# A change to a kernel

A Trainium2 kernel in raw Bass. Each change is traced through the code before it is run; then its result is given, and at the end why.

## The kernel

This version passes the check below. Parts that the changes do not touch are left out, as marked.

~~~python
import math
from contextlib import ExitStack
import numpy as np
import concourse.bass as bass
from concourse import mybir
F32 = mybir.dt.float32
BF16 = mybir.dt.bfloat16
I32 = mybir.dt.int32
ALU = mybir.AluOpType
ACT = mybir.ActivationFunctionType
AX = mybir.AxisListType
P = 128
T = 2048
E = 256
KT = E // P
NT = T // P
CH = 512
NC = T // CH
TPC = CH // P
H = 16
D0 = E // H
HP = H // KT
HID = 1024
HT = HID // P
# ... lines 25 to 28 left out
F_BANK, T_BANK = 4, 6
# ... lines 30 to 36 left out
class Steps:
# ... lines 38 to 45 left out
    def link(self, ins):
        self.mark(ins)
        self.sync()
def constants():
    f = np.float32
    c = {}
    i = np.arange(P)
    c["ident"] = np.eye(P, dtype=f)
    freq = (f(1.0 / 1024.0) ** np.linspace(0.0, 1.0, D0 // 4, dtype=f)).astype(f)
    freq = np.concatenate([freq, np.zeros(D0 // 4, f)])
    th = np.arange(T, dtype=f)[:, None] * freq[None, :]
    cos, sin = np.cos(th).astype(f), np.sin(th).astype(f)
    rope = np.stack([np.concatenate([cos, cos], 1), np.concatenate([sin, -sin], 1)])
    c["rope0"] = np.ascontiguousarray(rope.reshape(2, NT, P, D0).transpose(2, 0, 1, 3))
    start = 2.0 ** (-2.0 ** (-(math.log2(H) - 3)))
    slopes = np.array([start * start ** h for h in range(H)], dtype=f)
    r = np.exp(-slopes.astype(np.float64)).astype(f).astype(np.float64)
    diff = i[None, :] - i[:, None]
    c["dmask"] = np.where(diff[:, None, :] >= 0, r[None, :, None] ** np.maximum(diff, 0)[:, None, :], 0.0).astype(f)
    c["kdecay"] = (r[None, :] ** (P - 1.0 - i[:, None])).astype(f)
    heads = (np.arange(E) // D0).reshape(KT, P).T
    c["qdecay"] = (r[heads][:, :, None] ** (i[None, None, :] + 1.0)).astype(f)
    c["chunkdecay"] = (r[heads] ** float(P)).astype(f)
    c["headmask"] = (i[:, None] // D0 == np.arange(HP)[None, :]).astype(f)
    c["blockdiag"] = (i[:, None] // D0 == i[None, :] // D0).astype(f)
    neg = f(-1e30)
    c["mask_q"] = np.where(i[None, :] <= i[:, None], f(0), neg)
    c["mask_k"] = np.where(i[:, None] <= i[None, :], f(0), neg)
    ahead = i[None, :] - i[:, None] % WIN3
    seen = (ahead > 0) & (ahead <= WIN3)
    begun = seen & ((i[:, None] >= WIN3) | (i[None, :] >= WIN3))
    c["mask_w"] = np.where(np.stack([begun, seen], 1), f(0), neg).astype(f)
    h = np.ones((1, 1), f)
    while h.shape[0] < P:
        h = np.block([[h, h], [h, -h]])
# ... lines 81 to 88 stand in the diff
    rope = np.stack([np.concatenate([cos, cos], 1), np.concatenate([-sin, sin], 1)])
    c["rope3"] = np.ascontiguousarray(rope.reshape(2, NT, P, 64).transpose(2, 0, 1, 3))
    return c
def setup(nc, ctx):
# ... lines 93 to 101 left out
    k.X = sb("X", [P, NT, E])
    k.XT = sb("XT", [P, KT, T])
    k.ident = sb("ident", [P, P])
    k.identb = sb("identb", [P, P], BF16)
# ... lines 106 to 112 left out
    k.arena = sb("arena", [P, 43520])
    k.PS = ctx.enter_context(nc.psum_tensor("PS", [P, 8, CH], F32))
# ... lines 115 to 117 left out
    def view(off, shape, dt=F32):
# ... lines 119 to 121 left out
        per = 4 if dt in (F32, I32) else 2
        words = n * per // 4
# ... lines 124 to 142 left out
def tail_act(k, act, n, c, bank=T_BANK):
    act.wait_ge(k.tr_done, n + 1)
    act.activation(k.XT[:, :, CH * c:CH * (c + 1)], k.PS[:, bank:bank + 2, :], ACT.Copy).then_inc(k.xt_done, 1)
# ... lines 146 to 148 left out
def tail_sum(k, dve, n, c, row_scale=None, bank=F_BANK):
    dve.wait_ge(k.f_ready, n + 1)
    F = k.PS[:, bank:bank + 2, :].rearrange("p b (j e) -> p (b j) e", e=E)
    X = k.X[:, TPC * c:TPC * (c + 1), :]
    if row_scale is None:
        dve.tensor_tensor(k.R[:, :, :], F, X, ALU.add).then_inc(k.r_done, 1)
# ... lines 155 to 159 left out
def tail_stats(k, dve, st, n):
    dve.wait_ge(k.r_done, n + 1)
    for j in range(TPC):
        last = dve.bn_stats(k.stats[:, j, :], k.R[:, j, :])
    st.link(last)
    for j in range(TPC):
        last = dve.bn_aggr(k.mv[:, j, :], k.stats[:, j, :])
    st.link(last)
    dve.tensor_scalar(k.ve[:, :], k.mv[:, :, 1], LN_EPS, None, ALU.add).then_inc(k.ve_done, 1)
def tail_norm(k, dve, n, c):
    X = k.X[:, TPC * c:TPC * (c + 1), :]
    dve.wait_ge(k.rstd_done, n + 1)
    for j in range(TPC):
        last = dve.tensor_scalar(X[:, j, :], k.R[:, j, :], k.mv[:, j, 0:1], k.rstd[:, j:j + 1],
                                 ALU.subtract, ALU.mult)
    last.then_inc(k.xn_done, 1)
def tail_dve(k, dve, st, n, c, row_scale=None, bank=F_BANK):
# ... lines 177 to 184 left out
    def take(shape, dt=F32):
        nonlocal o
        n = 1
        for s in shape[1:]:
            n *= s
        ap = v(o, shape, dt)
        o += n * (4 if dt == F32 else 2) // 4
        return ap
# ... lines 193 to 202 left out
    a.wo = take([P, KT, E])
# ... lines 204 to 223 left out
    a.qb, a.sc, a.at = s("l0_q_blocks"), s("l0_scores"), s("l0_scores_decayed")
# ... lines 225 to 228 left out
def l0_sp(k, sp, I):
# ... lines 230 to 239 left out
    for dst, src in loads:
        sp.dma_start(dst, src).then_inc(a.ld, 16)
    a.nld = 16 * len(loads)
L0_LOADS = 16 * 13
def l0_pe(k, pe):
    a, PS = k.l0, k.PS
# ... lines 246 to 280 left out
    def scores(t):
        pe.wait_ge(a.qb, t + 1)
        for u in range(4):
            n = 4 * t + u
            if n >= 4:
                pe.wait_ge(a.at, n - 3)
            last = pe.matmul(PS[:, u, :], a.KTr[:, t, u // 2, :],
                             a.QB[:, t % 2, u // 2, 4 * (u % 2):4 * (u % 2) + 4, :], start=True, stop=True)
            last.then_inc(a.sc, 1)
# ... lines 290 to 292 left out
    def out(t):
# ... lines 294 to 300 left out
        for kt in range(KT):
            pe.matmul(O[:, kt, :], a.KV[:, kt, :], a.QD[:, t, kt, :], start=True, stop=False)
            pe.wait_ge(a.at, 4 * t + 2 * kt + 2)
# ... lines 304 to 339 left out
def l0_act(k, act, st):
    a, PS = k.l0, k.PS
# ... lines 342 to 344 left out
    for t in range(NT):
# ... lines 346 to 349 left out
        act.activation(a.VM[:, t, :, 1, D0:2 * D0], v4[:, :, 1, :], ACT.Copy).then_inc(a.v_ev, 1)
        act.wait_ge(a.qkT, t + 1)
        act.activation(a.QT[:, t, :, :], PS[:, 4 + t % 2, 0:E].rearrange("p (h i) -> p h i", h=KT), ACT.Copy)
        act.activation(a.KTr[:, t, :, :], PS[:, 4 + t % 2, E:2 * E].rearrange("p (h i) -> p h i", h=KT),
                       ACT.Copy).then_inc(a.kT_ev, 1)
    for t in range(NT):
        act.wait_ge(a.o, t + 1)
        O = PS[:, 4 + t % 2, 0:E].rearrange("p (h i) -> p h i", h=KT)
        act.activation(a.QT[:, t, :, :], O, ACT.Copy).then_inc(a.o_ev, 1)
# ... lines 359 to 363 left out
def l0_pool(k, pool, st):
# ... lines 365 to 371 left out
    for t in range(NT):
# ... lines 373 to 376 left out
        pool.tensor_tensor(a.QK[:, t % 2, :], a.QK[:, t % 2, :], a.T1[:, t % 2, :], ALU.add).then_inc(a.y, 1)
        pool.wait_ge(a.y, t + 1)
        pool.tensor_tensor(a.KD[:, t, :].rearrange("p (h d) -> p h d", h=H),
                           a.QK[:, t % 2, E:2 * E].rearrange("p (h d) -> p h d", h=H),
                           bc(a.kdecay, 2, D0), ALU.mult).then_inc(a.kd, 1)
    for t in range(NT):
        pool.wait_ge(a.kT_ev, t + 1)
        if t >= 2:
            pool.wait_ge(a.sc, 4 * (t - 1))
# ... lines 386 to 392 left out
def l0_dve(k, dve, st):
    a, PS = k.l0, k.PS
    dve.wait_ge(a.ld, L0_LOADS)
    for kt in range(KT):
        last = dve.tensor_scalar(a.wo[:, kt, :], a.wo[:, kt, :], a.rmsw[:, kt:kt + 1], None, ALU.mult)
# ... lines 398 to 402 left out
    for t in range(NT):
# ... lines 404 to 413 left out
        dve.tensor_tensor(q[:, :, half:D0], x[:, :, 0:half], bc(sin[:, half:D0], 1, 2 * H), ALU.mult).then_inc(a.rot, 1)
# ... lines 415 to 418 left out
    def decay_scores(t):
        for u in range(4):
            dve.wait_ge(a.sc, 4 * t + u + 1)
            if t >= 2 and u == 0:
                dve.wait_ge(a.o, t - 1)
            dve.tensor_tensor(a.AT[:, t % 2, 4 * u:4 * u + 4, :], PS[:, u, :].rearrange("p (h i) -> p h i", h=4),
                              a.dmask[:, 4 * u:4 * u + 4, :], ALU.mult).then_inc(a.at, 1)
# ... lines 426 to 438 left out
    dve.tensor_scalar(a.rs, PS[:, 7, 0:NT], 1.0 / E, 1e-5, ALU.mult, ALU.add).then_inc(a.rs_v, 1)
    dve.wait_ge(a.rs_p, 1)
    for c in range(NC):
        tail_dve(k, dve, st, c, c, row_scale=a.rs)
# ... lines 443 to 451 left out
def f_tile(k, j, bank=F_BANK):
    return k.PS[:, bank + j // 2, E * (j % 2):E * (j % 2) + E]
def add_bias(k, pool, s, bias, sem):
    for c in range(NC):
        pool.wait_ge(k.tr_done, NC * s + c + 1)
        X = k.X[:, TPC * c:TPC * (c + 1), :]
        pool.tensor_tensor(X, X, bc(bias, 1, TPC), ALU.add).then_inc(sem, 1)
# ... lines 459 to 473 left out
def l0f_pe(k, pe):
# ... lines 475 to 477 left out
        last = pe.matmul(k.PS[:, 0, 0:E], k.ones[:, :], a.abs[:, kt, :], start=kt == 0, stop=kt == KT - 1)
    last.then_inc(a.sum, 1)
    pe.wait_ge(a.bwd, 1)
    def main(c):
        pe.wait_ge(k.xt_done, NC + c + 1)
        for j in range(TPC):
            t = TPC * c + j
            for kt in range(KT):
                last = pe.matmul(f_tile(k, j), k.XT[:, kt, P * t:P * (t + 1)], a.bw[:, kt, :],
# ... lines 487 to 503 left out
def l0f_dve(k, dve, st):
    a = k.l0f
    dve.wait_ge(a.ld, 32)
    st.link(dve.tensor_scalar(a.bw, a.w, 0.0, 2.0, ALU.is_ge, ALU.mult))
    st.link(dve.tensor_scalar(a.bw, a.bw, -1.0, None, ALU.add))
    dve.wait_ge(a.sum, 1)
    st.link(dve.tensor_scalar(a.alpha, k.PS[:, 0, 0:E], 1.0 / E, None, ALU.mult))
    st.link(dve.tensor_tensor(a.bw, a.bw, bc(a.alpha, 1, KT), ALU.mult))
    st.link(dve.tensor_tensor(a.bw, a.bw, a.w, ALU.subtract))
    dve.tensor_tensor(a.bw, a.bw, a.w, ALU.add).then_inc(a.bwd, 1)
    for c in range(NC):
        dve.wait_ge(a.biased, c + 1)
        tail_dve(k, dve, st, NC + c, c)
PARTS = 6
SROWS = PARTS * D0
# ... lines 519 to 531 stand in the diff
        self.blocks = []
        self.units = []
        self.last_unit = []
        for i in range(NI1):
            c, g = i // 4, i % 4
            for j in range(TPC * (c + 1)):
# ... lines 538 to 554 stand in the diff
        self.units_at, self.mt_at, self.den_at, self.rdt_at, self.out_at, self.turn_at, self.sum_at = {}, {}, {}, {}, {}, {}, {}
        done = 0
        for n in self.steps:
            upto = self.units_by(n)
            self.units_at[n] = range(done, upto)
            done = upto
        for i in range(NI1):
            self.mt_at[self.first[i] - 4] = i
            if i < NI1 - 2:
                self.den_at[self.first[i + 1] + 1] = i
            self.rdt_at[self.first[i + 1] + 3] = i
        self.den_at[self.nb] = NI1 - 2
        self.den_at[self.nb + 1] = NI1 - 1
        self.rdt_at[self.nb + 2] = self.rdt_at.pop(self.first[NI1 - 1] + 3)
# ... lines 569 to 576 left out
        for n in self.steps:
# ... lines 578 to 586 left out
            if 0 <= n + 1 < self.nb:
                for r in range(G1):
# ... lines 589 to 593 left out
    def units_by(self, n):
        for i in range(NI1):
            end = self.first[i] - AHEAD1
            if n <= end:
                if i == 0:
                    return self.last_unit[0] + 1
                begin = self.first[i - 1] - AHEAD1
                size = self.last_unit[i] - self.last_unit[i - 1]
                return self.last_unit[i - 1] + 1 + size * (n - begin) // (end - begin)
        return len(self.units)
P1 = Plan1()
PREP1_AT = {-7: 2, -5: 3}
def l1_alloc(k):
# ... lines 607 to 609 left out
    def take(shape, dt=F32):
        nonlocal o
        n = 1
        for s in shape[1:]:
            n *= s
        ap = v(o, shape, dt)
        o += n * (4 if dt == F32 else 2) // 4
# ... lines 617 to 628 stand in the diff
    a.wo = take([P, H // 4, E])
    a.bias = take([P, E])
    a.mq = take([P, P])
    a.mk = take([P, P])
    a.mqb = take([P, P], BF16)
    a.mkb = take([P, P], BF16)
    a.denrow = take([P, G1])
# ... lines 636 to 653 stand in the diff
    a.rx, a.an, a.biased = s("l1_sum_inverse_spread"), s("l1_heads_normed"), s("l1_x_biased")
L1_LOADS = 16 * 8
def l1_sp(k, sp, I):
    a = k.l1
    sp.wait_ge(k.xt_done, 2 * NC)
    w = lambda n: I[n].rearrange("(t p) e -> p t e", p=P)
    for dst, src in [(a.w[:, :, 0:E], w("L1_attn_Wq")), (a.w[:, :, E:QK1], w("L1_attn_Wk")),
# ... lines 661 to 680 stand in the diff
        if i >= 1:
# ... lines 682 to 697 stand in the diff
    b = 4 * min(c, 1)
    if c == 0:
        pe.wait_ge(a.ld, L1_LOADS)
        pe.wait_ge(k.xt_done, 2 * NC + 1)
    else:
        pe.wait_ge(k.xt_done, 3 * NC)
    if c >= 2:
        pe.wait_ge(a.res, c)
# ... lines 706 to 710 left out
    if c >= 2:
        pe.wait_ge(a.ev, 2 * c)
    for j in range(TPC):
        t = TPC * c + j
        for kt in range(KT):
            last = pe.matmul(PS[:, b + 3, D0 * t:D0 * (t + 1)], k.XT[:, kt, P * t:P * (t + 1)], a.w[:, kt, QK1:],
                             start=kt == 0, stop=kt == KT - 1)
    last.then_inc(a.prj, 1)
def l1_high(k, act, c):
# ... lines 720 to 752 stand in the diff
        pe.wait_ge(a.mp, i + 1)
        if x >= 3:
            pe.wait_ge(a.e2, x - 2)
        for t in range(TPC):
            last = pe.transpose(PSb[0:MROWS * G1, 4 + x % 3, P * t:P * (t + 1)],
                                a.Mp[:, i % 2, t, :, :].rearrange("p a h -> p (a h)"), k.identb[:, :])
        last.then_inc(a.s2, 1)
    def score(n, r):
        i, j, lo = P1.blocks[n]
        c, g = i // 4, i % 4
# ... lines 763 to 768 stand in the diff
        rows = SROWS + MROWS
        last = pe.matmul(PS[:, b, lo:CH], a.KS[0:rows, P * j:P * (j + 1)], a.QS[0:rows, G1 * g + r, CH * c + lo:CH * (c + 1)],
                         start=True, stop=j < TPC * c)
        if j >= TPC * c:
            last = pe.matmul(PS[:, b, lo:lo + P], k.identb[:, :], a.mkb, start=False, stop=True)
        last.then_inc(a.s2, 1)
    def value(n):
# ... lines 776 to 779 left out
        pe.wait_ge(a.e2, P1.score_ring[n, G1 - 1] + 1)
        for r in range(G1):
# ... lines 782 to 784 left out
    def sums(i):
        x = P1.den_ring[i]
        pe.wait_ge(a.ot, i + 1)
        if i >= NI1 - 2:
            b = T1_BANK + i - (NI1 - 2)
            pe.wait_ge(k.xt_done, 4 * NC - 1)
        else:
            b = 2 * (x % 2)
            if x >= 2:
                pe.wait_ge(a.m1, x - 1)
        for t in range(TPC):
            last = pe.matmul(PS[:, b, G1 * t:G1 * (t + 1)], a.OT[:, i % 2, P * t:P * (t + 1)], a.denrow, start=True, stop=True)
# ... lines 797 to 806 left out
    def out(c, j):
        t = TPC * c + j
        if j == 0:
            pe.wait_ge(a.an, 4 * (c + 1))
            pe.wait_ge(k.r_done, NC * 2 + c)
        if t == 0:
# ... lines 813 to 819 stand in the diff
        units = list(P1.units_at[n])
        half = (len(units) + 1) // 2
        scored = 0 <= n + 1 < P1.nb
        if n in P1.mt_at:
            if n < 0:
                pe.wait_ge(a.res, NC)
                pe.wait_ge(a.ev, 2 * NC)
# ... lines 827 to 829 left out
        for u in units[:half]:
# ... lines 831 to 837 left out
        for u in units[half:]:
# ... lines 839 to 854 left out
def l1_act(k, act, st):
    a, PS = k.l1, k.PS
    PSb = PS[:, :, :].bitcast(BF16)
    act.wait_ge(a.z, 1)
    def split(c):
        if c >= 1:
            l1_high(k, act, c)
        act.wait_ge(a.prj, 2 * c + 2)
# ... lines 863 to 869 stand in the diff
        if i >= 2:
            act.wait_ge(a.mrow, 16 * (i - 1))
        act.activation(a.MT[0:MROWS * G1, i % 2, :], PSb[0:MROWS * G1, 4 + x % 3, 0:CH], ACT.Copy).then_inc(a.e2, 1)
# ... lines 873 to 880 stand in the diff
            x = P1.score_ring[n, r]
            act.wait_ge(a.s2, x + 1)
            act.activation(a.PB[:, n % 3, r, lo:CH], PS[:, 4 + x % 3, lo:CH], ACT.Exp, scale=D0 ** -0.5).then_inc(a.e2, 1)
    def values_out(i):
        act.wait_ge(a.pv, P1.first[i + 1])
        if i >= 2:
            act.wait_ge(a.an, i - 1)
        act.activation(a.OT[:, i % 2, :], PS[:, 7, :], ACT.Copy).then_inc(a.ot, 1)
    def inverse_out(i):
        x = P1.rdt_ring[i]
        act.wait_ge(a.s2, x + 1)
        act.activation(a.RD[:, i % 2, :], PS[:, 4 + x % 3, :], ACT.Copy).then_inc(a.e2, 1)
    split(0)
    split(1)
    for n in P1.steps:
        if n in PREP1_AT:
            split(PREP1_AT[n])
        if n in P1.mt_at:
            maxima_rows(P1.mt_at[n])
        if 0 <= n + 1 < P1.nb:
            exps(n + 1)
        if n + 1 in P1.first[1:]:
            values_out(P1.first.index(n + 1) - 1)
# ... lines 904 to 908 left out
def l1_pool(k, pool, st):
    a = k.l1
    pool.memset(a.VX[:, :, D0:D0 + 1], 1.0)
    st.link(pool.memset(a.VX[:, :, D0 + 1:32], 0.0))
    pool.memset(a.wo, 0.0).then_inc(a.z, 1)
    pool.wait_ge(a.ld, L1_LOADS)
    pool.tensor_copy(a.mqb, a.mq).then_inc(a.z, 1)
# ... lines 916 to 925 stand in the diff
        part = lambda p: a.Mp[:, i % 2, :, p, :]
        st.link(pool.tensor_copy(part(0), nm))
        st.link(pool.tensor_tensor(a.Mr, nm, part(0), ALU.subtract))
        st.link(pool.tensor_copy(part(1), a.Mr))
        pool.tensor_tensor(part(2), a.Mr, part(1), ALU.subtract).then_inc(a.mp, 1)
    def spread(i):
        pool.wait_ge(a.m1, P1.den_ring[i] + 1)
        if i >= 2:
            pool.wait_ge(a.s2, P1.rdt_ring[i - 2] + 1)
        pool.tensor_copy(a.RX[:, i % 2, :, :, :], bc(a.RT[:, i % 2, :, :], 3, 32)).then_inc(a.rx, 1)
    def normed(i):
# ... lines 937 to 945 stand in the diff
        if n in P1.den_at:
            spread(P1.den_at[n])
        if n in P1.rdt_at:
            normed(P1.rdt_at[n])
        if n in P1.sum_at:
            tail_pool(k, pool, st, 2 * NC + P1.sum_at[n])
# ... lines 952 to 990 stand in the diff
        b = 2 * (x % 2) if i < NI1 - 2 else T1_BANK + i - (NI1 - 2)
        if i >= 2:
            dve.wait_ge(a.rx, i - 1)
        dve.reciprocal(a.RT[:, i % 2, :, :], PS[:, b, 0:TPC * G1].rearrange("p (t r) -> p t r", t=TPC)).then_inc(a.m1, 1)
    split(0)
    split(1)
# ... lines 997 to 1003 stand in the diff
        if n in P1.den_at:
            inverse(P1.den_at[n])
        if n in P1.sum_at:
            c = P1.sum_at[n]
            dve.wait_ge(a.biased, c + 1)
            tail_dve(k, dve, st, 2 * NC + c, c, bank=F1_BANK)
    dve.wait_ge(a.biased, NC)
    tail_dve(k, dve, st, 3 * NC - 1, NC - 1, bank=F1_BANK)
def glu_alloc(k, a, name, o):
    a.h = k.view(o, [P, 2, HT, CH])
    a.sil = k.view(o + 2 * HT * CH, [P, 2, CH])
# ... lines 1015 to 1017 left out
def glu_pe(k, pe, a, s, down_ready):
    PS = k.PS
    def up(c):
        pe.wait_ge(k.xt_done, NC * s + c + 1)
        for it in range(HT):
            n = HT * c + it
# ... lines 1024 to 1035 left out
    def main(c):
        if c + 1 < NC:
            up(c + 1)
        else:
            pe.wait_ge(a.h_s, HT * NC)
        if c == 0:
            down_ready()
        for j in range(TPC):
            for it in range(HT):
                last = pe.matmul(f_tile(k, j), a.h[:, c % 2, it, P * j:P * (j + 1)], a.down[:, it, :],
                                 start=it == 0, stop=it == HT - 1)
# ... lines 1047 to 1049 left out
def glu_act(k, act, a, s):
    for c in range(NC):
        for it in range(HT):
            n = HT * c + it
# ... lines 1054 to 1061 left out
def glu_dve(k, dve, st, a, s):
    def hidden(c):
        for it in range(HT):
            n = HT * c + it
# ... lines 1066 to 1071 left out
    for c in range(NC):
        if c + 1 < NC:
            hidden(c + 1)
        tail_dve(k, dve, st, NC * s + c, c)
# ... lines 1076 to 1092 stand in the diff
    a.bfd_s = k.sem("l1f_bfd_s")
    a.hmm = k.sem("l1f_hmm")
    a.hev = k.sem("l1f_hev")
    a.w = k.sem("l1f_w")
    a.wd = k.sem("l1f_wd")
    a.su_s = k.sem("l1f_su_s")
def l1f_sp(k, sp, I):
# ... lines 1100 to 1102 left out
    for dst, src in [(a.raw[:, 0, :, :], r(I["L1_ffn_W_up"])), (a.raw[:, 1, :, :], r(I["L1_ffn_W_gate"])),
                     (a.rawd, r(I["L1_ffn_W_down"])),
                     (a.sc, I["L1_ffn_Wscale_ug"].rearrange("(a i) -> a i", a=2).partition_broadcast(P)),
                     (a.scd, I["L1_ffn_Wscale_dp"].partition_broadcast(P)), (a.su, I["L1_ffn_SU_ug"]),
                     (a.sud, I["L1_ffn_SU_dp"]), (a.had, I["hadamard"])]:
        sp.dma_start(dst, src).then_inc(a.ld, 16)
def l1f_pe(k, pe):
    a, PS = k.l1f, k.PS
    pe.wait_ge(a.ld, 16 * 8)
    for m in range(2):
        pe.wait_ge(a.bf_s, m + 1)
        for n in range(4):
# ... lines 1115 to 1117 left out
            pe.matmul(PS[:, n, :], a.had, a.bf[:, m, n // 2, CH * (n % 2):CH * (n % 2) + CH],
                      start=True, stop=True).then_inc(a.hmm, 1)
    pe.wait_ge(a.bfd_s, 1)
    for n in range(4):
        pe.wait_ge(a.hev, 4 + n + 1)
        pe.matmul(PS[:, n, :], a.had, a.bfd[:, 2 * n:2 * n + 2, :], start=True, stop=True).then_inc(a.hmm, 1)
# ... lines 1124 to 1127 left out
def l1f_pool(k, pool, st):
# ... lines 1129 to 1131 left out
    src, dst = a.rawd, a.bfd
    for m in (4, 2, 1):
# ... lines 1134 to 1140 left out
        src, dst = dst, src
# ... lines 1142 to 1144 left out
def l1f_dve(k, dve, st):
    a, PS = k.l1f, k.PS
    dve.wait_ge(a.ld, 16 * 8)
    for m in range(2):
        dve.tensor_tensor(a.bf[:, m, 0, :], a.raw[:, m, 0, :], a.raw[:, m, 1, :], ALU.add)
        dve.tensor_tensor(a.bf[:, m, 1, :], a.raw[:, m, 0, :], a.raw[:, m, 1, :], ALU.subtract).then_inc(a.bf_s, 1)
    dve.tensor_scalar(a.su, a.su, 1.0 / math.sqrt(E), None, ALU.mult)
    st.link(dve.tensor_scalar(a.sud, a.sud, 1.0 / math.sqrt(HID), None, ALU.mult))
    for m, w in enumerate((a.up, a.gate)):
        for n in range(4):
            dve.wait_ge(a.hmm, 4 * m + n + 1)
            cols = slice(CH * (n % 2), CH * (n % 2) + CH)
# ... lines 1157 to 1168 left out
    def take(shape, dt=F32):
        nonlocal o
        n = 1
        for s in shape[1:]:
            n *= s
        ap = k.view(o, shape, dt)
        o += n
        return ap
# ... lines 1177 to 1202 left out
def l2_sp(k, sp, I):
# ... lines 1204 to 1206 left out
    for dst, src in [(a.wu, r(I["L2_attn_Wu"])), (a.wv, r(I["L2_attn_Wv"])), (a.wg1, r(I["L2_attn_Wg1"])),
# ... lines 1208 to 1210 left out
        sp.dma_start(dst, src).then_inc(a.ld, 16)
def l2_pe(k, pe):
    a, PS = k.l2, k.PS
    pe.wait_ge(a.ld, 16 * 10)
    def front(c):
        pe.wait_ge(k.xt_done, NC * 4 + c + 1)
        X = lambda kt: k.XT[:, kt, CH * c:CH * (c + 1)]
# ... lines 1218 to 1254 left out
    a, PS = k.l2, k.PS
# ... lines 1256 to 1281 left out
def l2_dve(k, dve, st):
    a, PS = k.l2, k.PS
    dve.wait_ge(a.ld, 16 * 10)
    def front(c):
        for r in range(KT):
# ... lines 1287 to 1290 left out
            dve.scalar_tensor_tensor(a.UG, PS[:, 2, :], a.bu[:, r:r + 1], g, ALU.add, ALU.mult).then_inc(a.u_s, 1)
# ... lines 1292 to 1295 left out
            dve.scalar_tensor_tensor(a.VG, PS[:, 3, :], a.bv[:, r:r + 1], g, ALU.add, ALU.mult).then_inc(a.v_s, 1)
# ... lines 1297 to 1326 left out
    a.sc = v(5 * n, [P, 2, n], BF16)
# ... lines 1328 to 1337 left out
    a.down = a.q[:, 1, :].rearrange("p (t e) -> p t e", t=HT)
# ... lines 1339 to 1351 left out
def l2f_sp(k, sp, I):
# ... lines 1353 to 1356 left out
    sp.dma_start(a.w[:, 1, :].rearrange("p (t e) -> p t e", t=HT), r(I["L2_ffn_W_proj"])).then_inc(a.ld, 16)
    sp.wait_ge(k.xt_done, NC * 6)
    sp.dma_start(a.g64, I["group64"]).then_inc(a.ld, 16)
def l2f_pe(k, pe):
    a, PS = k.l2f, k.PS
# ... lines 1362 to 1380 left out
    def main(c):
        if c + 1 < NC:
            up(c + 1)
        else:
            pe.wait_ge(a.h_s, HT * NC)
# ... lines 1386 to 1400 left out
def l2f_act(k, act, st):
    a = k.l2f
    act.wait_ge(a.ld, 48)
    for m in range(2):
        act.activation(a.wb[:, m, :], a.w[:, m, :], ACT.Copy).then_inc(a.wb_s, 1)
# ... lines 1406 to 1418 left out
def l2f_pool(k, pool, st):
    a = k.l2f
    def squares(c):
        if c >= 2:
            pool.wait_ge(a.ssq, c - 1)
        for it in range(HT):
            pool.wait_ge(a.h_s, HT * c + it + 1)
# ... lines 1426 to 1432 left out
        pool.tensor_scalar(a.sq[:, 0:1], a.sq[:, 0:1], 1.0, 0.0, ALU.mult, ALU.add).then_inc(a.acc_s, 1)
# ... lines 1434 to 1442 left out
def l2f_dve(k, dve, st):
    a, PS = k.l2f, k.PS
    dve.wait_ge(a.ld, 48)
    def ternary(m):
# ... lines 1447 to 1458 left out
        dve.tensor_tensor(a.q[:, m, :], a.thr, a.w[:, m, :], ALU.add).then_inc(a.w_s, 1)
# ... lines 1460 to 1488 left out
    def take(shape, dt=F32):
        nonlocal o
        n = 1
        for s in shape[1:]:
            n *= s
        ap = k.view(o, shape, dt)
        o += n * (2 if dt == BF16 else 4) // 4
        return ap
    a.W12 = take([P, H, E])
    a.qc = take([P, T])
    a.KT = take([P, WIN3 + T])
# ... lines 1500 to 1510 left out
    a.rq, a.NM, a.L, a.ES, a.Z = (take([P, NT, H]) for _ in range(5))
# ... lines 1512 to 1539 left out
    a.s, a.nm, a.z_s, a.e, a.es = s("l3_scores"), s("l3_shift"), s("l3_sink_shifted"), s("l3_exps"), s("l3_sink_exps")
    a.lr, a.pn, a.pt, a.pt_ev = s("l3_sum_inverse"), s("l3_probs"), s("l3_probs_transposed"), s("l3_probs_t_evacuated")
    a.o, a.o_ev, a.at_used = s("l3_values"), s("l3_values_evacuated"), s("l3_heads_projected")
def l3_sp(k, sp, I):
# ... lines 1544 to 1555 left out
    for dst, src in loads:
        sp.dma_start(dst, src).then_inc(a.ld, 16)
# ... lines 1558 to 1566 left out
def l3_uses():
    use6, use7, at = 0, 0, {}
# ... lines 1569 to 1571 left out
        at[key] = (use6, use7)
# ... lines 1573 to 1604 left out
def l3_pe(k, pe):
    a, PS = k.l3, k.PS
# ... lines 1607 to 1626 left out
    def keys(c):
# ... lines 1628 to 1646 left out
    def project(t, r):
        pe.wait_ge(a.b6, L3_USES["qc", t // TPC][0])
        side_free(("project", t, r))
        cols = slice(CH * r, CH * (r + 1))
        for b, rows in ((6, slice(0, QC3)), (7, slice(QC3, P))):
# ... lines 1652 to 1669 left out
        S = PS[:, n % 2, :].rearrange("p (i n) -> p i n", i=G3)
# ... lines 1671 to 1706 left out
    pe.wait_ge(a.w12_ev, H // 2)
# ... lines 1708 to 1746 left out
def l3_act(k, act, st):
    a, PS = k.l3, k.PS
# ... lines 1749 to 1753 left out
    def keys_in(c):
# ... lines 1755 to 1759 left out
        act.activation(a.V[:, TPC * c:TPC * c + 2, :], kv[:, 0:2, D3:], ACT.Copy).then_inc(a.b6, 1)
        act.activation(a.V[:, TPC * c + 2:TPC * c + 4, :], kv[:, 2:4, D3:], ACT.Copy).then_inc(a.b7, 1)
    def compressed(c):
        act.wait_ge(a.qc_mm, c + 1)
        act.activation(a.qc[:, CH * c:CH * (c + 1)], PS[:, 6, :], ACT.Copy).then_inc(a.b6, 1)
# ... lines 1765 to 1769 left out
    def keys_out(c):
        act.wait_ge(a.k_tr, c + 1)
        act.activation(a.KT[:, WIN3 + CH * c:WIN3 + CH * (c + 1)], PS[:, 7, :], ACT.Copy, scale=a.wkq).then_inc(a.b7, 1)
    def projected(t, r):
# ... lines 1774 to 1776 left out
        for b, sem in ((6, a.b6), (7, a.b7)):
            h = 8 * (b - 6) + 4 * r
            act.activation(a.Q[:, t % 2, h:h + 4, :], PS[:, b, :].rearrange("p (h d) -> p h d", h=4), ACT.Copy).then_inc(sem, 1)
# ... lines 1780 to 1784 left out
    def turned(t, half, b, sem):
# ... lines 1786 to 1789 left out
        act.activation(a.QT[:, t % 2, h:h + 4, :], PS[:, b, :].rearrange("p (h i) -> p h i", h=4), ACT.Copy).then_inc(sem, 1)
    def exps(n):
        t, g = n // GT3, n % GT3
        act.wait_ge(a.nm, n + 1)
        if n >= 3:
            act.wait_ge(a.pt, n - 2)
        S = PS[:, n % 2, :].rearrange("p (i n) -> p i n", i=G3)
# ... lines 1797 to 1803 left out
    def probs_out(n):
# ... lines 1805 to 1807 left out
        act.activation(a.PT[:, n % 2, :, :], PS[:, 2, :].rearrange("p (i q) -> p i q", i=G3), ACT.Copy).then_inc(a.pt_ev, 1)
# ... lines 1809 to 1847 left out
def l3_pool(k, pool, st):
# ... lines 1849 to 1857 left out
    pool.tensor_scalar(a.wkq, a.wkq, D3 ** -0.5, 0.0, ALU.mult, ALU.add).then_inc(a.prep, 1)
    def keys_add(c):
        pool.wait_ge(a.k_rot, c + 1)
        pool.tensor_tensor(a.Kb[:, :, 0:ROT], a.T1k, a.T2k, ALU.add).then_inc(a.k_add, 1)
# ... lines 1862 to 1865 left out
    def add(t):
        pool.wait_ge(a.q_rot, t + 1)
        pool.tensor_tensor(a.Q[:, t % 2, :, 0:ROT], a.T1, a.T2, ALU.add).then_inc(a.q_add, 1)
    def rms(t):
        pool.wait_ge(a.q_ms, t + 1)
        pool.tensor_tensor(a.rq[:, t, :], a.rq[:, t, :], k.mhalf[:, 0:H], ALU.pow).then_inc(a.q_rs, 1)
    def sink_shift(n):
        t, hs = n // GT3, slice(G3 * (n % GT3), G3 * (n % GT3) + G3)
        pool.wait_ge(a.nm, n + 1)
        pool.tensor_tensor(a.Z[:, t, hs], a.NM[:, t, hs], a.sink[:, hs], ALU.add).then_inc(a.z_s, 1)
# ... lines 1876 to 1901 left out
def l3_dve(k, dve, st):
    a, PS = k.l3, k.PS
# ... lines 1904 to 1917 left out
    def keys_ms(c):
# ... lines 1919 to 1921 left out
        dve.tensor_scalar(a.rk[:, tiles], a.rk[:, tiles], 1.0 / D3, 1e-6, ALU.mult, ALU.add).then_inc(a.k_ms, 1)
# ... lines 1923 to 1933 left out
    def queries_ms(t):
        dve.wait_ge(a.q_sq, t + 1)
        st.link(dve.tensor_reduce(a.rq[:, t, :], a.SQ, AX.X, ALU.add))
        dve.tensor_scalar(a.rq[:, t, :], a.rq[:, t, :], 1.0 / D3, 1e-6, ALU.mult, ALU.add).then_inc(a.q_ms, 1)
# ... lines 1938 to 1942 left out
    def maxima(n):
        t, hs = n // GT3, slice(G3 * (n % GT3), G3 * (n % GT3) + G3)
        dve.wait_ge(a.s, n + 1)
        S = PS[:, n % 2, :].rearrange("p (i n) -> p i n", i=G3)
# ... lines 1947 to 1950 left out
        dve.scalar_tensor_tensor(a.NM[:, t, hs], a.NM[:, t, hs], -1.0, a.nsink[:, hs], ALU.mult, ALU.min).then_inc(a.nm, 1)
# ... lines 1952 to 1973 left out
        last = n >= NG3
# ... lines 1975 to 2006 left out
    a.sc = v(6144, [P, 2, HID])
    a.scd = v(8192, [P, E])
    a.up, a.gate = v(8704, [P, KT, HID]), v(10752, [P, KT, HID])
    a.down = v(12800, [P, HT, E])
# ... lines 2011 to 2014 left out
def l3f_sp(k, sp, I):
# ... lines 2016 to 2018 left out
    for dst, src in [(a.ri[:, 1, :, :], r(I["L3_ffn_gate_w"])), (a.ri[:, 0, :, :], r(I["L3_ffn_up_w"])),
# ... lines 2020 to 2022 left out
        sp.dma_start(dst, src).then_inc(a.ld, 16)
# ... lines 2024 to 2033 left out
def l3f_dve(k, dve, st):
    a = k.l3f
    dve.wait_ge(a.ld, 16 * 6)
    for m, w in ((1, a.gate), (0, a.up)):
        dve.scalar_tensor_tensor(w, a.ri[:, m, :, :], -128.0, bc(a.sc[:, m, :], 1, KT), ALU.add, ALU.mult).then_inc(a.w, 1)
    dve.scalar_tensor_tensor(a.down, a.rd, -128.0, bc(a.scd, 1, HT), ALU.add, ALU.mult).then_inc(a.w, 1)
# ... lines 2040 to 2060 left out
def cols(v):
    return np.ascontiguousarray(np.reshape(v, (-1, P)).T)
def host_inputs(inputs):
    d = {n: np.ascontiguousarray(inputs[n]) for n in DATA}
    for n in COLS:
        d[n] = cols(inputs[n])
    for n in TRANSPOSED:
        d[n] = np.ascontiguousarray(np.transpose(inputs[n]))
    d["L2_attn_conv_w"] = np.ascontiguousarray(np.reshape(inputs["L2_attn_conv_w"], (KT, P, 3)).transpose(1, 0, 2))
    w1 = np.reshape(inputs["L3_attn_out_w1"], (4, CH, KT, P))
# ... lines 2071 to 2077 stand in the diff
    with ExitStack() as ctx:
        k = setup(nc, ctx)
        L = LAYERS[:upto]
        for l in L:
# ... lines 2082 to 2085 left out
        def _(sp):
            for l in L:
                l[2](k, sp, I)
            for c in range(NC):
                sp.wait_ge(k.xn_done, NC * (len(L) - 1) + c + 1)
                sp.dma_start(out[0, CH * c:CH * (c + 1), :].rearrange("(j p) e -> p j e", p=P),
                             k.X[:, TPC * c:TPC * (c + 1), :]).then_inc(stored, 16)
# ... lines 2093 to 2112 left out
def kernel(**inputs):
# ... lines 2114 to 2117 left out
    I = {n[3:]: nc.dram_tensor(n, a.shape, mybir.dt.from_np(a.dtype), kind="ExternalInput").ap()
         for n, a in arrays.items()}
    out = nc.dram_tensor("out", (1, T, E), F32, kind="ExternalOutput").ap()
    build(nc, I, out)
    done = run_bass_kernel_spmd(nc, [arrays], core_ids=[0])
    return done.results[0]["out"]
~~~

## The check

Each version is built for the chip and then run in the instruction-level simulator with its race detector on. The run must end, and the outputs must be finite and agree with the reference within bounds. A version can fail by a data race, a semaphore race, a deadlock, NaN or inf, wrong values, a read of memory that it has not written, or a refusal by the build. The simulator fills memory that was never written with NaN and refuses most reads of bytes that still belong to an earlier tile.

## Change 1, to the kernel above

~~~diff
--- before.py
+++ after.py
@@ -81,8 +81,9 @@
     c["hadamard"] = h.astype(f)
     c["group64"] = (i[:, None] // 64 == i[None, :] // 64).astype(f)
     c["denrow"] = (i[:, None] == 32 * np.arange(4)[None, :] + D0).astype(f)
-    p = np.where(i < SROWS, i % PARTS, -1)
-    c["krow"] = np.stack([(p >= 0) & (p < 3), (i >= SROWS) & (i < SROWS + MROWS), (p == 3) | (p == 4), p == 5], 1).astype(f)
+    first, p = i < PACK, np.where(i < SROWS, i % 3, -1)
+    high, mid = np.where(first, (p == 0) | (p == 1), p == 0), np.where(first, p == 2, p == 1)
+    c["krow"] = np.stack([high, (i >= SROWS) & (i < SROWS + MROWS), mid, ~first & (p == 2)], 1).astype(f)
     inv = (1.0 / 10000.0 ** (np.arange(0, 64, 2, dtype=f) / f(64))).astype(f)
     ang = np.arange(T, dtype=f)[:, None] * inv[None, :]
     cos, sin = np.cos(ang).astype(f), np.sin(ang).astype(f)
@@ -519,13 +520,14 @@
 MROWS = 3
 QK1 = E + P
 QKV1 = QK1 + D0
-SPLIT_DMAS = 12
+PACK = 3 * D0
+ODD = 64
+HALF_DMAS = 6
 G1 = 4
 NI1 = NC * (H // G1)
 AHEAD1 = 7
 F1_BANK = 0
 T1_BANK = 2
-ROWS_OF_HIGH, ROWS_OF_MID, ROWS_OF_LOW = (0, 3, 5), (1, 4), (2,)
 class Plan1:
     def __init__(self):
         self.first = [0]
@@ -538,17 +540,9 @@
                 self.blocks.append((i, j, P * max(0, j - TPC * c)))
             self.first.append(len(self.blocks))
             for t in range(TPC):
-                n = P * (t + 1)
-                for h in range(0, G1, 2):
-                    if c == 0:
-                        self.units.append((i, t, h, 2, 0, 1, n))
-                    if c == 1:
-                        self.units += [(i, t, h, 1, 0, 2, n), (i, t, h + 1, 1, 0, 2, n)]
-                    if c == 2:
-                        self.units += [(i, t, h, 1, 0, 2, CH), (i, t, h + 1, 1, 0, 2, CH), (i, t, h, 2, 2, 1, n)]
-                    if c == 3:
-                        self.units += [(i, t, h, 1, 0, 2, CH), (i, t, h, 1, 2, 2, n),
-                                       (i, t, h + 1, 1, 0, 2, CH), (i, t, h + 1, 1, 2, 2, n)]
+                for pair in range(G1 // 2):
+                    for kc in range(c + 1):
+                        self.units.append((i, t, pair, kc, P * (t + 1) if kc == c else CH))
             self.last_unit.append(len(self.units) - 1)
         self.nb = len(self.blocks)
         self.steps = range(-AHEAD1, self.nb + 4)
@@ -617,12 +611,11 @@
         return ap
     a.QS = take([P, H, T], BF16)
     a.KS = take([P, T], BF16)
+    a.QO = take([P, H // 2, T], BF16)
+    a.KO = take([P, T], BF16)
     a.VX = take([P, NT, 32])
-    a.AN = take([P, H // 4, T])
+    first_parts = o
     a.PB = take([P, 3, 4, CH])
-    parts_at = o - 21 * CH
-    a.hb, a.mb, a.lb = (v(parts_at + 6 * CH * i, [P, NC, 3, CH], BF16) for i in range(3))
-    a.r1 = v(parts_at + 18 * CH, [P, 3, CH])
     a.OT = take([P, 2, CH])
     a.RD = take([P, 2, CH])
     a.w = take([P, KT, QKV1])
@@ -636,18 +629,27 @@
     a.krow = take([P, 4])
     a.kpart = take([P, 2, CH], BF16)
     a.NM = take([P, 2, TPC, G1])
-    a.MA = take([P, 2, 2, TPC, G1])
+    a.MA = take([P, 2, NC, TPC, G1])
     a.Mr = take([P, TPC, G1])
     a.Mp = take([P, 2, TPC, MROWS, G1], BF16)
     a.MT = take([P, 2, CH], BF16)
     a.RT = take([P, 2, TPC, G1])
     a.RX = take([P, 2, TPC, G1, 32])
     assert o <= 41000, o
+    last_parts = o
+    words = v(0, [P, H, T // 2])
+    first = v(o, [P, H // 4, 2, CH // 2])
+    later = [words[:, H // 2:H, CH // 2 * c:CH // 2 * (c + 1)].rearrange("p (g u) n -> p g u n", u=2) for c in range(NC - 1)]
+    a.AN = [first] + later
+    in_arena = lambda at: [v(at + 3 * CH // 2 * i, [P, 3, CH], BF16) for i in range(3)]
+    in_stack = lambda c: [a.QS[:, 3 * i:3 * i + 3, CH * c:CH * (c + 1)] for i in range(3)]
+    a.hb, a.mb, a.lb = zip(in_arena(first_parts), in_stack(2), in_stack(3), in_arena(last_parts))
+    a.r1 = words[:, 9:15, CH // 2 * 3:CH // 2 * 4]
     s = k.sem
     a.ld, a.ldo, a.z = s("l1_weights_loaded"), s("l1_wo_loaded"), s("l1_buffers_set")
     a.prj, a.ev = s("l1_projected"), s("l1_high_and_v_evacuated")
     a.res, a.mid, a.low = s("l1_residual"), s("l1_middle_part"), s("l1_low_part")
-    a.stack = [s("l1_even_parts_stacked"), s("l1_odd_parts_stacked")]
+    a.first_half, a.odd, a.second_half = s("l1_first_rows_stacked"), s("l1_odd_heads_moved"), s("l1_other_rows_stacked")
     a.s1, a.m1, a.nm, a.mp = s("l1_maxima_scores"), s("l1_maxima_bank_drained"), s("l1_maxima"), s("l1_maxima_parts")
     a.mrow = s("l1_maxima_rows")
     a.s2, a.e2, a.pv, a.ot = s("l1_scores"), s("l1_scores_bank_drained"), s("l1_values"), s("l1_values_evacuated")
@@ -661,20 +663,33 @@
                      (a.w[:, :, QK1:QKV1], w("L1_attn_Wv")), (a.bias, I["L1_attn_bo"].partition_broadcast(P)),
                      (a.mq, I["mask_q"]), (a.mk, I["mask_k"]), (a.denrow, I["denrow"]), (a.krow, I["krow"])]:
         sp.dma_start(dst, src).then_inc(a.ld, 16)
-    def stack(c, part, rows):
-        for p in rows:
-            for m in range(KT):
-                sp.dma_start(a.QS[p:SROWS:PARTS, HP * m:HP * (m + 1), CH * c:CH * (c + 1)],
-                             part[:, c, m, :]).then_inc(a.stack[c % 2], 16)
-    def stack_chunk(c):
+    def stack(c, part, p, done):
+        first = p // PACK * PACK
+        for m in range(KT):
+            sp.dma_start(a.QS[p:first + PACK:3, HP * m:HP * (m + 1), CH * c:CH * (c + 1)], part[c][:, m, :]).then_inc(done, 16)
+    def first_rows(c):
+        if c >= 2:
+            sp.wait_ge(a.second_half, 16 * HALF_DMAS * c)
+        if c == 3:
+            sp.wait_ge(a.low, 2 * c + 2)
         sp.wait_ge(a.ev, 2 * c + 1)
-        if c >= 2:
-            sp.wait_ge(a.stack[c % 2], 16 * SPLIT_DMAS)
-        stack(c, a.hb, ROWS_OF_HIGH)
+        stack(c, a.hb, 0, a.first_half)
+        stack(c, a.hb, 2, a.first_half)
         sp.wait_ge(a.mid, c + 1)
-        stack(c, a.mb, ROWS_OF_MID)
-        sp.wait_ge(a.low, 2 * c + 1)
-        stack(c, a.lb, ROWS_OF_LOW)
+        stack(c, a.mb, 1, a.first_half)
+        sp.wait_ge(a.first_half, 16 * HALF_DMAS * (c + 1))
+        if c >= 1:
+            sp.wait_ge(a.odd, 16 * 2 * c)
+        cols = slice(CH * c, CH * (c + 1))
+        sp.dma_start(a.QO[ODD:ODD + PACK, :, cols], a.QS[0:PACK, 1:H:2, cols]).then_inc(a.odd, 16)
+        sp.wait_ge(a.low, 2 * c + 2)
+        sp.dma_start(a.KO[ODD:ODD + PACK, cols], a.KS[0:PACK, cols]).then_inc(a.odd, 16)
+    def other_rows(c):
+        if c >= 1:
+            sp.wait_ge(a.second_half, 16 * HALF_DMAS * c)
+        stack(c, a.hb, PACK + 2, a.second_half)
+        stack(c, a.mb, PACK + 1, a.second_half)
+        stack(c, a.lb, PACK, a.second_half)
     def maxima_rows(i):
         c, g = i // 4, i % 4
         sp.wait_ge(a.e2, P1.mt_ring[i] + 1)
@@ -682,16 +697,22 @@
             sp.wait_ge(a.mrow, 16 * i)
         sp.dma_start(a.QS[SROWS:SROWS + MROWS, G1 * g:G1 * (g + 1), CH * c:CH * (c + 1)],
                      a.MT[0:MROWS * G1, i % 2, :]).then_inc(a.mrow, 16)
-    stack_chunk(0)
-    stack_chunk(1)
-    stack_chunk(2)
+    first_rows(0)
+    other_rows(0)
+    first_rows(1)
     maxima_rows(0)
-    stack_chunk(3)
+    other_rows(1)
+    maxima_rows(1)
+    first_rows(2)
+    other_rows(2)
+    maxima_rows(2)
+    first_rows(3)
+    other_rows(3)
     sp.wait_ge(a.z, 1)
     wo = I["L1_attn_Wo"].rearrange("(g r d) e -> r d g e", r=4, d=D0)
     for r in range(4):
         sp.dma_start(a.wo[32 * r:32 * r + D0, :, :], wo[r]).then_inc(a.ldo, 16)
-    for i in range(1, NI1):
+    for i in range(3, NI1):
         maxima_rows(i)
 def l1_project(k, pe, c):
     a, PS = k.l1, k.PS
@@ -720,33 +741,32 @@
     a = k.l1
     b = 4 * min(c, 1)
     act.wait_ge(a.prj, 2 * c + 1)
-    act.activation(a.hb[:, c, :, :], k.PS[:, b:b + 3, :], ACT.Copy).then_inc(a.ev, 1)
+    act.activation(a.hb[c], k.PS[:, b:b + 3, :], ACT.Copy).then_inc(a.ev, 1)
 def l1_pe(k, pe):
     a, PS = k.l1, k.PS
     PSb = PS[:, :, :].bitcast(BF16)
-    flat = PS[:, :, :].rearrange("p b n -> p (b n)")
     l1_project(k, pe, 1)
     pe.wait_ge(a.res, 1)
     pe.wait_ge(a.ev, 2)
     pe.wait_ge(a.z, 3)
     def unit(u):
-        i, t, h0, nh, kc0, nkc, n = P1.units[u]
+        i, t, pair, kc, n = P1.units[u]
         c, g = i // 4, i % 4
         x = P1.unit_ring[u]
         if u == 0 or P1.units[u - 1][0] // 4 != c:
-            pe.wait_ge(a.stack[c % 2], 16 * SPLIT_DMAS * (c // 2 + 1))
-            pe.wait_ge(a.low, 2 * c + 2)
+            pe.wait_ge(a.first_half, 16 * HALF_DMAS * (c + 1))
+            pe.wait_ge(a.odd, 16 * 2 * (c + 1))
         if x >= 2:
             pe.wait_ge(a.m1, x - 1)
-        for e in range(nh):
-            q = a.QS[0:SROWS, G1 * g + h0 + e, CH * c + P * t:CH * c + P * (t + 1)]
-            for b in range(nkc):
-                kc = kc0 + b
-                o = 2 * CH * (x % 2) + CH * (nkc * e + b)
-                w = n if kc == c else CH
-                last = pe.matmul(flat[:, o:o + w], q, a.KS[0:SROWS, CH * kc:CH * kc + w], start=True, stop=kc < c)
-            if kc == c:
-                last = pe.matmul(flat[:, o + n - P:o + n], k.identb[:, :], a.mqb, start=False, stop=True)
+        b = 2 * (x % 2)
+        h = G1 * g + 2 * pair
+        at = slice(CH * c + P * t, CH * c + P * (t + 1))
+        keys = slice(CH * kc, CH * kc + n)
+        pe.matmul(PS[:, b, 0:n], a.QS[0:PACK, h, at], a.KS[0:PACK, keys], start=True, stop=kc < c)
+        last = pe.matmul(PS[:, b + 1, 0:n], a.QO[ODD:ODD + PACK, h // 2, at], a.KO[ODD:ODD + PACK, keys], start=True, stop=kc < c)
+        if kc == c:
+            for e in range(2):
+                last = pe.matmul(PS[:, b + e, n - P:n], k.identb[:, :], a.mqb, start=False, stop=True)
         last.then_inc(a.s1, 1)
     def turn_maxima(i):
         x = P1.mt_ring[i]
@@ -763,6 +783,7 @@
         x = P1.score_ring[n, r]
         if n == P1.first[i] and r == 0:
             pe.wait_ge(a.mrow, 16 * (i + 1))
+            pe.wait_ge(a.second_half, 16 * HALF_DMAS * (c + 1))
         if x >= 3:
             pe.wait_ge(a.e2, x - 2)
         b = 4 + x % 3
@@ -813,7 +834,7 @@
             pe.wait_ge(a.ldo, 16 * 4)
             pe.wait_ge(a.m1, P1.unit_ring[P1.last_unit[-1]] + 1)
         for g in range(4):
-            last = pe.matmul(f_tile(k, j, F1_BANK), a.AN[:, g, P * t:P * (t + 1)], a.wo[:, g, :], start=g == 0, stop=g == 3)
+            last = pe.matmul(f_tile(k, j, F1_BANK), a.AN[c][:, g, j // 2, P * (j % 2):P * (j % 2 + 1)], a.wo[:, g, :], start=g == 0, stop=g == 3)
         if j == TPC - 1:
             last.then_inc(k.f_ready, 1)
     for n in P1.steps:
@@ -863,7 +884,7 @@
         act.activation(a.VX[:, TPC * c:TPC * (c + 1), 0:D0],
                        PS[:, 4 * min(c, 1) + 3, TPC * D0 * c:TPC * D0 * (c + 1)].rearrange("p (j d) -> p j d", d=D0), ACT.Copy).then_inc(a.ev, 1)
         act.wait_ge(a.res, c + 1)
-        act.activation(a.mb[:, c, :, :], a.r1, ACT.Copy).then_inc(a.mid, 1)
+        act.activation(a.mb[c].rearrange("p m (u n) -> p m u n", u=2), a.r1.rearrange("p (m u) n -> p m u n", u=2), ACT.Copy).then_inc(a.mid, 1)
     def maxima_rows(i):
         x = P1.mt_ring[i]
         act.wait_ge(a.s2, x + 1)
@@ -873,8 +894,8 @@
     def exps(n):
         i, j, lo = P1.blocks[n]
         if n == 0:
-            for par in range(2):
-                act.wait_ge(a.stack[par], 16 * SPLIT_DMAS * 2)
+            act.wait_ge(a.first_half, 16 * HALF_DMAS)
+            act.wait_ge(a.second_half, 16 * HALF_DMAS)
         if n >= 3:
             act.wait_ge(a.pv, n - 2)
         for r in range(G1):
@@ -916,10 +937,10 @@
     pool.tensor_copy(a.mkb, a.mk).then_inc(a.z, 1)
     add_bias(k, pool, 2, a.bias, a.biased)
     def parts(i):
-        if i // 4 < 2:
+        if i < 4:
             pool.wait_ge(a.m1, P1.unit_ring[P1.last_unit[i]] + 1)
         else:
-            pool.wait_ge(a.nm, i - 7)
+            pool.wait_ge(a.nm, i - 3)
         if i >= 2:
             pool.wait_ge(a.s2, P1.mt_ring[i - 2] + 1)
         nm = a.NM[:, i % 2, :, :]
@@ -937,9 +958,10 @@
         c, g = i // 4, i % 4
         pool.wait_ge(a.e2, P1.rdt_ring[i] + 1)
         if i == 0:
-            for par in range(2):
-                pool.wait_ge(a.stack[par], 16 * SPLIT_DMAS * 2)
-        pool.tensor_tensor(a.AN[:, g, CH * c:CH * (c + 1)], a.OT[:, i % 2, :], a.RD[:, i % 2, :], ALU.mult).then_inc(a.an, 1)
+            pool.wait_ge(a.first_half, 16 * HALF_DMAS * NC)
+            pool.wait_ge(a.second_half, 16 * HALF_DMAS * NC)
+        halves = lambda ap: ap.rearrange("p (u n) -> p u n", u=2)
+        pool.tensor_tensor(a.AN[c][:, g, :, :], halves(a.OT[:, i % 2, :]), halves(a.RD[:, i % 2, :]), ALU.mult).then_inc(a.an, 1)
     for n in P1.steps:
         if n in P1.mt_at:
             parts(P1.mt_at[n])
@@ -952,39 +974,38 @@
     tail_pool(k, pool, st, 3 * NC - 1)
 def l1_dve(k, dve, st):
     a, PS = k.l1, k.PS
-    flat = PS[:, :, :].rearrange("p b n -> p (b n)")
     def split(c):
         b = 4 * min(c, 1)
         dve.wait_ge(a.ev, 2 * c + 1)
         if c >= 1:
             dve.wait_ge(a.mid, c)
             dve.wait_ge(a.low, 2 * c)
-        dve.tensor_tensor(a.r1, PS[:, b:b + 3, :], a.hb[:, c, :, :], ALU.subtract).then_inc(a.res, 1)
+        wide = lambda ap: ap.rearrange("p m (u n) -> p m u n", u=2)
+        r1 = a.r1.rearrange("p (m u) n -> p m u n", u=2)
+        dve.tensor_tensor(r1, wide(PS[:, b:b + 3, :]), wide(a.hb[c]), ALU.subtract).then_inc(a.res, 1)
         dve.wait_ge(a.mid, c + 1)
-        dve.tensor_tensor(a.lb[:, c, :, :], a.r1, a.mb[:, c, :, :], ALU.subtract).then_inc(a.low, 1)
-        st.link(dve.tensor_scalar(a.kpart[:, 0, :], a.hb[:, c, 2, :], a.krow[:, 0:1], a.krow[:, 1:2], ALU.mult, ALU.add))
-        st.link(dve.scalar_tensor_tensor(a.kpart[:, 1, :], a.mb[:, c, 2, :], a.krow[:, 2:3], a.kpart[:, 0, :],
+        dve.tensor_tensor(wide(a.lb[c]), r1, wide(a.mb[c]), ALU.subtract).then_inc(a.low, 1)
+        st.link(dve.tensor_scalar(a.kpart[:, 0, :], a.hb[c][:, 2, :], a.krow[:, 0:1], a.krow[:, 1:2], ALU.mult, ALU.add))
+        st.link(dve.scalar_tensor_tensor(a.kpart[:, 1, :], a.mb[c][:, 2, :], a.krow[:, 2:3], a.kpart[:, 0, :],
                                          ALU.mult, ALU.add))
         dve.wait_ge(a.low, 2 * c + 1)
-        dve.scalar_tensor_tensor(a.KS[:, CH * c:CH * (c + 1)], a.lb[:, c, 2, :], a.krow[:, 3:4], a.kpart[:, 1, :],
+        dve.scalar_tensor_tensor(a.KS[:, CH * c:CH * (c + 1)], a.lb[c][:, 2, :], a.krow[:, 3:4], a.kpart[:, 1, :],
                                  ALU.mult, ALU.add).then_inc(a.low, 1)
     def unit(u):
-        i, t, h0, nh, kc0, nkc, n = P1.units[u]
+        i, t, pair, kc, n = P1.units[u]
         c = i // 4
         x = P1.unit_ring[u]
         dve.wait_ge(a.s1, x + 1)
         if i >= 2 and P1.units[u - 1][0] != i:
             dve.wait_ge(a.mp, i - 1)
-        o = 2 * CH * (x % 2)
-        dst = a.NM[:, i % 2, t, h0:h0 + nh] if c < 2 else a.MA[:, i % 2, kc0 // 2, t, h0:h0 + nh]
-        if nh == 2:
-            src = flat[:, o:o + 2 * CH].rearrange("p (h n) -> p h n", h=2)[:, :, 0:n]
-        else:
-            src = flat[:, o:o + CH * (nkc - 1) + n]
-        dve.tensor_reduce(dst, src, AX.X, ALU.max, negate=True).then_inc(a.m1, 1)
+        b = 2 * (x % 2)
+        heads = slice(2 * pair, 2 * pair + 2)
+        dst = a.NM[:, i % 2, t, heads] if c == 0 else a.MA[:, i % 2, kc, t, heads]
+        dve.tensor_reduce(dst, PS[:, b:b + 2, 0:n], AX.X, ALU.max, negate=True).then_inc(a.m1, 1)
     def combine(i):
         dve.wait_ge(a.m1, P1.unit_ring[P1.last_unit[i]] + 1)
-        dve.tensor_tensor(a.NM[:, i % 2, :, :], a.MA[:, i % 2, 0, :, :], a.MA[:, i % 2, 1, :, :], ALU.min).then_inc(a.nm, 1)
+        seen = a.MA[:, i % 2, 0:i // 4 + 1, :, :].rearrange("p n t r -> p t r n")
+        dve.tensor_reduce(a.NM[:, i % 2, :, :], seen, AX.X, ALU.min).then_inc(a.nm, 1)
     def inverse(i):
         x = P1.den_ring[i]
         dve.wait_ge(a.s1, x + 1)
@@ -997,7 +1018,7 @@
     for n in P1.steps:
         for u in P1.units_at[n]:
             unit(u)
-            if u in P1.last_unit and P1.units[u][0] >= 8:
+            if u in P1.last_unit and P1.units[u][0] >= 4:
                 combine(P1.units[u][0])
         if n in PREP1_AT:
             split(PREP1_AT[n])
@@ -1076,17 +1097,17 @@
 def l1f_alloc(k):
     k.l1f = a = Names()
     v = k.view
-    a.raw = v(0, [P, 2, KT, HID])
-    a.rawd = v(4096, [P, HT, E])
-    a.sc = v(6144, [P, 2, HID])
-    a.scd = v(8192, [P, E])
-    a.su = v(8448, [P, KT])
-    a.sud = v(8450, [P, HT])
-    a.had = v(8464, [P, P])
+    a.raw = v(17408, [P, 2, KT, HID])
+    a.rawd = v(21504, [P, HT, E])
+    a.sc = v(23552, [P, 2, HID])
+    a.scd = v(25600, [P, E])
+    a.su = v(25856, [P, KT])
+    a.sud = v(25858, [P, HT])
+    a.had = v(25872, [P, P])
     a.bf = v(8704, [P, 2, KT, HID])
     a.up, a.gate = v(12800, [P, KT, HID]), v(14848, [P, KT, HID])
-    a.bfd = v(16896, [P, HT, E])
-    a.down = v(18944, [P, HT, E])
+    a.bfd = v(0, [P, HT, E])
+    a.down = v(2048, [P, HT, E])
     glu_alloc(k, a, "l1f", 21000)
     a.ld = k.sem("l1f_ld")
     a.bf_s = k.sem("l1f_bf_s")
@@ -2071,7 +2092,7 @@
     d["L3_attn_out_w1"] = np.ascontiguousarray(w1.transpose(3, 2, 0, 1))
     wq = np.reshape(inputs["L1_attn_Wq"], (E, KT, HP, D0))
     d["L1_attn_Wq"] = np.ascontiguousarray(wq.transpose(0, 1, 3, 2)).reshape(E, E)
-    d["L1_attn_Wk"] = np.ascontiguousarray(np.pad(np.repeat(inputs["L1_attn_Wk"], PARTS, axis=1), ((0, 0), (0, P - SROWS))))
+    d["L1_attn_Wk"] = np.ascontiguousarray(np.pad(np.tile(np.repeat(inputs["L1_attn_Wk"], 3, axis=1), (1, 2)), ((0, 0), (0, P - SROWS))))
     d.update(constants())
     return d
 def build(nc, I, out, upto=8):
~~~

### Trace

1. Hunks in order.
- `krow`: new row pattern.
- Constants: `PACK=48`, `ODD=64`, `HALF_DMAS=6`.
- `Plan1.units`: now (i, t, pair, kc, n).
- `l1_alloc`: adds `QO` and `KO`; moves `AN`, `hb/mb/lb` and `r1` into `QS` or the arena's end; `MA` gets four slots; new semaphores `first_half`, `odd`, `second_half`.
- `l1_sp`: new stacking order.
- `l1_high`, PE `unit`/`score`/`out`, ACT `split`/`exps`, Pool `parts`/`normed`, DVE `split`/`unit`/`combine`: follow.
- `l1f_alloc`: raw weights move to 17408 and up, `bfd` to 0, `down` to 2048.
- Host: `Wk` columns reordered.

2. Algebra. `np.repeat(...,3)` tiled twice gives row p dimension (p%48)//3. The destination `QS[p:first+PACK:3]` for p=0 is 0:48:3, 16 rows; for p=50 it is 50:96:3, 16 rows. The source has 128 partitions, ordered d then head, matching 16 x 8. Rows 0..47: qh·kh, qm·kh, qh·km. Rows 48..95: ql·kh, qm·km, qh·kl. These are the same six products as before. Rows 96..98 get 1 from `krow[:,1:2]`. The maxima see only the first three products, but the same rounded shift enters numerator and denominator, so a slightly smaller maximum only rescales them. Values hold.

3. Does the space fit? In words: QS 16384, KS 17408, QO 25600, KO 26624, VX 27136, PB 33280, OT 34304, RD 35328, w 36128, wo 37152, bias 37408, masks 37792, denrow and krow 37800, kpart 38312, NM 38344, MA 38472, Mr 38488, Mp 38536, MT 39048, RT 39080, RX 40104. The assert at 41000 holds. `AN[0]` ends at 42152 and the last parts at 40104+2304=42408, below 43520.

4. Where do the parts live? `zip` over four lists of three gives tuples indexed by chunk: chunk 0 at 27136 (inside PB), chunk 1 in QS columns of chunk 2 (heads 0..8), chunk 2 in QS columns of chunk 3 (heads 0..8), chunk 3 at 40104. `r1` is heads 9..14 of chunk 3's columns, disjoint from heads 0..8.

5. Is chunk 1's data overwritten too early? `first_rows(2)` waits `second_half` 192, so both groups of chunk 1 have been read: `first_half` 192 was waited on, and `low` 4 covers DVE's KS reads. `first_rows(3)` waits `second_half` 288 and `low` 8, and 8 is the last split's final increment, so `r1` and chunk 2's parts are dead. Chunk 0's parts are overwritten by `exps(0)`, which waits `second_half` 96; those DMAs were issued after `low` 2. `AN[0]` overlays chunk 3's parts; `normed(0)` waits 384 on both semaphores. Closed.

6. Could a DMA semaphore be met by mixed increments? Chunk c+1's `first_half` DMAs start after the wait for 96(c+1). `second_half` has `wait_ge(..., 96*c)` before each group. `odd` has the wait for 32c before each pair. Each waited total is therefore the full count, as the Trainium skill's DMA page requires.

7. Does SP's order deadlock? Block starts are first = 0, 4, 8, 12, 16, 24. Maxima turns come at steps -4, 0, 4. `maxima_rows(0)` needs chunk 0 units, whose waits are `first_half` 96 and `odd` 32, issued before it. Score 0 needs `second_half` 96, also before. `maxima_rows(1)` needs no chunk 2 row. Chunk 1 units begin after step 5 and need `first_half` 192, issued before `maxima_rows(0)`. `normed(0)` at step 7 wants all halves; SP reaches them after `maxima_rows(2)`, step 4, and `low` 8 comes from step -5. Chunk 2 units come far later. No cycle.

8. QO copy: it reads QS rows 0..47 while `other_rows` writes rows 48..95 and maxima write 96..98. Disjoint. `odd` gates its PE readers, and KO is copied after `low` 2c+2.

9. Row tiles: the even matmul uses rows 0..47 into bank b, the odd one rows 64..111 into bank b+1. The PSUM page of the Trainium skill warns of two row tiles in one bank; here the banks differ. Each opens with `start=True`. The mask uses all 128 rows afterwards and accumulates on written columns n-P..n. Increments sit on the last matmul and matmuls complete in order. DVE drains `b:b+2`, and the `m1` wait at x-1 guards reuse.

10. Maxima: for c=1, i=4, t=0, pair 0: kc 0 with n=512, kc 1 with n=128, into `MA` slots 0 and 1. `combine` takes the min over two slots after the `m1` wait; its free pattern is (t, r, n), three dims. The first combine is i=4, so Pool's `nm >= i-3` is 1, matching. `NM` reuse is held by `mp >= i-1`. DVE `split` operands have free dims 3, 2, 256, also three.

11. `AN[1..3]` overlay heads 8..15 of QS chunks 0..2. `normed(4)` comes after inverse 4's drain, which follows all chunk 0 scores and maxima on the in-order PE. `AN[3]` uses chunk 2 columns while chunk 3's are being read. `out` indexes `[g, j//2, P*(j%2)]`, matching `halves`. Closed.

12. `l1f`: loads land in 17408..26000, inside QO and KO, below VX at 26624. Their start wait is left out; it formerly protected QS. `bf`, 8704..12800, overlays `AN`, but DVE writes it after its last tail. `bfd`, 0..2048, is heads 0 and 1, free of `AN`. GLU `h` at 21000..29192 now overlays rawd, sc, scd, sud and had. DVE's `hidden` follows `l1f_dve`; the down evacuation and Pool's end are left out. `down` now stays live at 2048..4096; where and when layer 2 loads is also left out. No printed line shows a clash.

13. Forecast: the riskiest new access is the parking of parts and `r1` in QS, closed by the `second_half` and `low` waits in `first_rows`. The remaining doubt is layer 1's FFN layout against unseen waits. A pass is expected; a data race there would be the alternative.

Verdict before the run: it passes the check (chance of passing: 73 in 100).

### Result

The version passed the check. It also gave the right result on a Trainium2 chip.

## Why change 1 passed

A near version failed with a data race:

~~~text
RaceCondition: Single-core race (core 0)
WRITE(arena) without proper synchronization with prior op READ(arena) that updates l1_other_rows_stacked to 112, but this WRITE only waited on l1_other_rows_stacked >= 96. Both are SDMA packets (numbered per (queue, engine) ring, over the whole run, in the order their producers registered them): prior is packets on HWDGE queue of SP (qSPDynamicHW) engines 0,1,2,3,4,5,6,7,8,9,10,11,12,13,14,15 (#50 on engine 0); current is packets on HWDGE queue of SP (qSPDynamicHW) engines 0,1,2,3,4,5,6,7,8,9,10,11,12,13,14,15 (#57 on engine 0): the two DMAs spray these bytes over their engines differently (or [cut]
[cut]
~~~

From that version to this one (the hunks that bear on the fault; 2 others are left out):

~~~diff
--- before.py
+++ after.py
@@ -670,10 +670,11 @@
     def first_rows(c):
         if c >= 2:
-            sp.wait_ge(a.second_half, 16 * HALF_DMAS * (c - 1))
-        sp.wait_ge(a.low, 2 * c + 1)
+            sp.wait_ge(a.second_half, 16 * HALF_DMAS * c)
         if c == 3:
             sp.wait_ge(a.low, 2 * c + 2)
+        sp.wait_ge(a.ev, 2 * c + 1)
         stack(c, a.hb, 0, a.first_half)
         stack(c, a.hb, 2, a.first_half)
+        sp.wait_ge(a.mid, c + 1)
         stack(c, a.mb, 1, a.first_half)
         sp.wait_ge(a.first_half, 16 * HALF_DMAS * (c + 1))
~~~

The riskiest access is where the parts are parked. `in_stack(2)` places chunk 1's `hb`, `mb` and `lb` in heads 0 to 8 of `a.QS`, in the columns that `first_rows(2)` fills. `in_stack(3)` does the same for chunk 2 and `first_rows(3)`.

The line that keeps it right is `sp.wait_ge(a.second_half, 16 * HALF_DMAS * c)`. It asks for 192 before chunk 2 is stacked and 288 before chunk 3, so `other_rows(c - 1)` has finished reading. The earlier first-half reads are covered by the `a.first_half` wait inside `first_rows(c - 1)`.

The near version had `16 * HALF_DMAS * (c - 1)`, which is 96 for c = 2. Its message names a read that raises `l1_other_rows_stacked` to 112 and a write that waited only for 96. Since 112 = 96 + 16, the read is the first DMA of `other_rows(1)`, likely of `hb`; the write is likely a stacking DMA of `first_rows(2)`.

The rule comes from the message and from the Trainium skill's DMA page: two DMAs on one queue that spray the shared bytes over their engines differently are not ordered, and the full completion count shows that the earlier one is done.

For chunk 3, `sp.wait_ge(a.low, 2 * c + 2)` asks for 8. It keeps `a.r1`, in heads 9 to 14 of those columns, until DVE has finished with it. That line stands in both versions; dropping it is not run.

The trace in hindsight. Step 5 decided it: it found that `first_rows(2)` waits for 192 and `first_rows(3)` for 288 and `low` 8. The near run failed on the first of those counts.

No step that the verdict rests on is false. Two lists are incomplete: step 1 sends the parts to `QS` or the arena's end, but chunk 0's lie inside `PB`, as step 4 says; and in step 12 `h` also overlays `su` and the end of `raw`, 21000 to 21504.

Recounted: 40104 words at the assert, ends at 42152 and 42408 against 43520, `normed(0)` waiting for 384, and loads ending at 26000.

Step 12 rested on left-out lines: the start wait of the layer 1 FFN loads, the down evacuation, Pool's end and layer 2's loads. The pass settles that doubt for the simulator; the right result on the chip is a separate observation of one version. The pass also agrees with step 2, where the maxima keep three of the six products, and with step 9's two row tiles in separate banks.

To carry over. When temporary data is parked inside a buffer that later DMAs fill, check that the wait before the fill asks for the full count of every DMA still reading the parked data, including the chunk just before, even when all are issued from one queue.
